# A change to a kernel

A Trainium2 kernel in Tile for eight cores. Each change is traced through the code before it is run; then its result is given, and at the end why.

## The inputs

From the reference program:

~~~python
kernel_name = 'mk_xattn_ffn_d1_seqx_r2_340537'
~~~

The reference program's inputs, by name, type and shape, before any split over the cores:

~~~text
x: bfloat16 [8, 512, 2048]
ctx_4096: bfloat16 [8, 512, 2048]
L0_ffn_W: bfloat16 [2048, 2048]
L0_ffn_bias: bfloat16 [2048]
L0_ffn_A: bfloat16 [16, 16, 2048]
L0_ffn_Bf: bfloat16 [16, 2048, 16]
L0_ffn_coeffs: bfloat16 [16]
L0_ffn_scales: bfloat16 [16]
~~~

## The kernel

This version passes the check below.

~~~python
import numpy as np
import concourse.bass as bass
import concourse.tile as tile
from concourse import mybir
from concourse.libnrt import (
    PhysicalAddress,
    get_dma_mask_from_physical,
    logical_to_physical_core_id,
)
BF = mybir.dt.bfloat16
FH = mybir.dt.float16
F32 = mybir.dt.float32
OP = mybir.AluOpType
ACT = mybir.ActivationFunctionType
ENG = mybir.EngineType
GROUPS = [list(range(8))]
P = 128
CORES = ("core_a", "core_b", "hbm")
def input_shard_spec():
    return {
        "x": (CORES, None, None),
        "ctx_4096": (CORES, None, None),
        "L0_ffn_W": (CORES, None),
        "L0_ffn_Bf": (None, CORES, None),
    }
def _bases():
    s = 1 / np.sqrt(512.0)
    ks = np.concatenate([[256], np.arange(1, 256)])[None, :]
    cyc, odd = 2 * np.pi * ks / 512, 2 * np.pi * (2 * np.arange(256)[None, :] + 1) / 1024
    j = np.arange(256)[:, None]
    h = np.where(j == 0, 0.5, 1.0)
    FC, FS, NC, NS = (s * f(w * (j - 255.5)) for w in (cyc, odd) for f in (np.cos, np.sin))
    KC, KS, KN, KM = (s * f(w * j) * h for w in (cyc, odd) for f in (np.cos, np.sin))
    FC[:, 0] = 0
    KS[:, 0] = 0
    KS[0, 0] = 0.5
    dc = np.zeros((256, 128))
    dc[:, 0] = h[:, 0] / 1024
    last = np.zeros((128, 128))
    last[0, 0] = 0.5
    wr = np.where(ks.T == 256, 1.0, 2.0)
    t = np.arange(256)[None, :] + 0.5
    IC, IS = wr * np.cos(cyc.T * t), -wr * np.sin(cyc.T * t)
    IC[0] = 0
    HC, HS = np.cos(odd.T * t), -np.sin(odd.T * t)
    fold = lambda m: m.reshape(2, 128, -1).transpose(1, 0, 2).reshape(128, -1)
    fwd = np.concatenate([fold(m) for m in (FC, FS, KC, KS, dc)] + [last] + [fold(m) for m in (KN, KM, NC, NS)], 1)
    GC = IC / 2
    GC[0] = 1
    inv = np.concatenate([fold(m) for m in (IC, IS, GC, IS / 2, HC, HS)], 1)
    eye = np.eye(128)
    eyes = np.concatenate([eye, eye, eye, -eye], 1)
    return (a.astype(np.float16) for a in (fwd, inv, eyes))
def kernel(tc, ins, outs):
    nc = tc.nc
    x, ctx = ins["x"], ins["ctx_4096"]
    W, A, Bf = ins["L0_ffn_W"], ins["L0_ffn_A"], ins["L0_ffn_Bf"]
    out = outs[0]
    fwd_np, inv_np, eyes_np = _bases()
    fwd_d = nc.inline_tensor(fwd_np, name="fwd_basis")
    inv_d = nc.inline_tensor(inv_np, name="inv_basis")
    eyes_d = nc.inline_tensor(eyes_np, name="eyes")
    NFW = fwd_np.shape[1]
    land = nc.dram_tensor("land", [3, 7, P * 1024], BF)
    turned = nc.dram_tensor("turned", [512, 2048], FH)
    from contextlib import ExitStack
    with ExitStack() as es:
        pool = lambda name, bufs=1, **k: es.enter_context(tc.sbuf_pool(name=name, bufs=bufs, **k))
        const = pool("const")
        keep = pool("keep")
        small = pool("small", 4)
        mids = ExitStack()
        mpool = lambda name, bufs: mids.enter_context(tc.sbuf_pool(name=name, bufs=bufs))
        mid, dbl, tri, quad = mpool("mid", 1), mpool("dbl", 2), mpool("tri", 3), mpool("quad", 4)
        ps = es.enter_context(tc.psum_pool(name="ps", bufs=2))
        xt = keep.tile([P, 4, 2048], BF, name="xt")
        x2 = xt[:].bitcast(FH)
        wall = keep.tile([P, 8, 16, 256], FH, name="wall")
        wmine = keep.tile([P, 16, 256], FH, name="wmine")
        fwd = const.tile([P, NFW], FH, name="fwd")
        inv = const.tile([P, 6, 2, 256], FH, name="inv")
        eyes = const.tile([P, 512], FH, name="eyes")
        vl = const.tile([P, 2048], BF, name="vl")
        eyeb = const.tile([P, P], BF, name="eyeb")
        bt = const.tile([P, 2, 256], FH, name="bt")
        eps = const.tile([P, 1], F32, name="eps")
        junk = const.tile([P, 1], F32, name="junk")
        avg = const.tile([P, P], FH, name="avg")
        xi = const.tile([P, 2], mybir.dt.int32, name="xi")
        ki = const.tile([P, 2, 4], mybir.dt.int32, name="ki")
        mv1 = const.tile([P, 4, 2], F32, name="mv1")
        rs1 = const.tile([P, 4], F32, name="rs1")
        wa = wall[:, 0:2].rearrange("p a j o -> p (a j o)").bitcast(BF).rearrange("p (i d) -> p i d", i=4)
        mrow = wall[:, 3, 0, :]
        jk = wall[:, 2, 0:8].rearrange("p j o -> p (j o)")
        tt, ts = nc.vector.tensor_tensor, nc.vector.tensor_scalar
        at = bass.IndirectOffsetOnAxis
        order, first_order = ExitStack(), ExitStack()
        order.enter_context(tc.manual_schedule(engines={ENG.PE, ENG.Activation, ENG.DVE}))
        first_order.enter_context(tc.manual_schedule(engines={ENG.Pool, ENG.SP}))
        nc.vector.memset(eps[:], 1e-5)
        nc.vector.memset(avg[:], -1 / 2048.0)
        nc.scalar.activation(junk[:], eps[:], ACT.Sqrt)
        nc.gpsimd.iota(xi[:], pattern=[[-P, 2]], base=511, channel_multiplier=-1)
        for j in range(2):
            nc.sync.dma_start(out=xt[:, j, :], in_=x[0, j * P : (j + 1) * P, :])
            last_x = nc.gpsimd.indirect_dma_start(out=xt[:, 2 + j, :], out_offset=None, in_=x[0], in_offset=at(ap=xi[:, j : j + 1], axis=0))
        nc.gpsimd.iota(ki[:], pattern=[[-P * 4, 2], [1, 4]], base=1020, channel_multiplier=-4)
        kts = []
        def load_ctx(c):
            kt = dbl.tile([P, 4, 512], BF, name="kt")
            first = nc.sync.dma_start(out=kt[:, 0:2, :], in_=ctx[0, 255:511, c * 512 : (c + 1) * 512].rearrange("(j p) f -> p j f", p=P))
            for j in range(2):
                nc.gpsimd.indirect_dma_start(
                    out=kt[:, 2 + j, :],
                    out_offset=None,
                    in_=ctx[0].rearrange("r (c f) -> (r c) f", c=4),
                    in_offset=at(ap=ki[:, j, c : c + 1], axis=0),
                )
            nc.sync.dma_start(out=vl[:, c * 512 : (c + 1) * 512], in_=ctx[0, 511, c * 512 : (c + 1) * 512].partition_broadcast(P))
            kts.append(kt)
            return first
        load_ctx(0)
        nc.gpsimd.dma_start(out=fwd[:, 0:2432], in_=fwd_d[:, 0:2432])
        nc.gpsimd.dma_start(out=inv[:, 0:2], in_=inv_d[:, 0:1024].rearrange("p (m t f) -> p m t f", m=2, t=2))
        tc.add_manual_dep(
            load_ctx(1).ins,
            last_x.ins.name,
            mybir.DependencyInfo(mybir.DependencyClass.Sync, mybir.DependencyReason.DATA),
            reason="x first",
        )
        nc.gpsimd.dma_start(out=fwd[:, 2432:NFW], in_=fwd_d[:, 2432:NFW])
        bfl = wall[:, 3, 2:4, :].bitcast(BF)
        cw = small.tile([P, 2, 2], BF, name="cw", bufs=1)
        wv = small.tile([P, 2], F32, name="wv", bufs=1)
        def load_weights():
            nc.sync.dma_start(out=eyes[:], in_=eyes_d[:, :])
            nc.sync.dma_start(out=wa[:, 0:2, :], in_=W[:, :].rearrange("(h p) d -> p h d", p=P))
            for h in range(2):
                nc.sync.dma_start(
                    out=bfl[:, h, :].rearrange("p (e r) -> p e r", e=16),
                    in_=Bf[:, h * P : (h + 1) * P, :].rearrange("e o r -> o e r"),
                )
                for i, nm in enumerate(("L0_ffn_coeffs", "L0_ffn_scales")):
                    src = ins[nm][h * 8 : (h + 1) * 8].unsqueeze(1).unsqueeze(2).to_broadcast([8, 16, 1])
                    nc.sync.dma_start(out=cw[:, h, i : i + 1], in_=src)
            nc.sync.dma_start(out=wa[:, 2:4, :], in_=A[:, :, :].rearrange("e r d -> (e r) d").rearrange("(h p) d -> p h d", p=P))
            nc.sync.dma_start(out=inv[:, 2:6], in_=inv_d[:, 1024:3072].rearrange("p (m t f) -> p m t f", m=4, t=2))
        FC, FS, KC, KS, KN, KM, NC, NS = range(8)
        fb = lambda m, t, f: fwd[:, m * 512 + (m >= 4) * 384 + t * 256 + f * P :][:, 0:P]
        IC, IS, GC, GS, HC, HS = range(6)
        vl2 = vl[:].bitcast(FH)
        def dft(dst, m, src, extra=(), tag="a"):
            for f in range(2):
                out = ps.tile([P, 512], F32, name="dftps", tag=tag, bufs=4 if tag == "a" else 2)
                mms = [(fb(m, t, f), src[:, t, :]) for t in range(2)] + (list(extra) if f == 0 else [])
                for i, (a, b) in enumerate(mms):
                    nc.tensor.matmul(out[:], lhsT=a, rhs=b, start=(i == 0), stop=(i == len(mms) - 1))
                nc.scalar.copy(dst[:, f, :], out[:])
        KF, K, QF, Q, S = ([None] * 4 for _ in range(5))
        def k_fold(c, eng, parts=range(3)):
            cs = slice(c * 512, (c + 1) * 512)
            kt = kts[c]
            if 0 in parts:
                KF[c] = dbl.tile([P, 2, 512], FH, name="ke"), kt[:, 0:2, :].bitcast(FH)
            ke, ko = KF[c]
            if 0 in parts:
                eng.tensor_tensor(out=ke[:], in0=kt[:, 0:2, :], in1=kt[:, 2:4, :], op=OP.add)
            if 1 in parts:
                eng.tensor_tensor(out=ko, in0=kt[:, 0:2, :], in1=kt[:, 2:4, :], op=OP.subtract)
                if c:
                    eng.tensor_copy(ko[0:1, 0, :], vl2[0:1, cs])
            if 2 in parts:
                eng.tensor_tensor(out=ke[:], in0=ke[:], in1=vl2[:, cs].unsqueeze(1).to_broadcast([P, 2, 512]), op=OP.subtract)
        def k_cyc(c, parts=(0, 1)):
            ke, ko = KF[c]
            if 0 in parts:
                K[c] = tri.tile([P, 4, 512], FH, name="kc"), tri.tile([P, 4, 512], FH, name="ks")
                dft(K[c][0][:, 0:2], KC, ke)
            if 1 in parts:
                const_part = [(fwd[:, 2048 + t * P : 2176 + t * P], ke[:, t, :]) for t in range(2)]
                if c == 0:
                    const_part.append((fwd[0:1, 2304:2432], vl2[0:1, 0:512]))
                dft(K[c][1][:, 0:2], KS, ko, const_part)
        def k_odd(c):
            (ke, ko), (kc, ks) = KF[c], K[c]
            dft(kc[:, 2:4], KN, ke)
            dft(ks[:, 2:4], KM, ko)
        def q_norm(c, later=False):
            cs = slice(c * 512, (c + 1) * 512)
            xn = dbl.tile([P, 4, 512], FH, name="xn")
            QF[c] = dbl.tile([P, 2, 512], FH, name="qe"), xn
            def tile(j):
                ts(out=xn[:, j, :], in0=xt[:, j, cs], scalar1=mv1[:, j, 0:1], scalar2=rs1[:, j : j + 1], op0=OP.subtract, op1=OP.mult)
            parts = [lambda j=j: tile(j) for j in range(4)]
            if later:
                return parts
            for f in parts:
                f()
        def q_pair(c):
            qe, xn = QF[c]
            tt(out=qe[:], in0=xn[:, 0:2, :], in1=xn[:, 2:4, :], op=OP.add)
            tt(out=xn[:, 0:2, :], in0=xn[:, 0:2, :], in1=xn[:, 2:4, :], op=OP.subtract)
        def q_dft(c):
            qe, qo = QF[c]
            Q[c] = qc, qs = mid.tile([P, 2, 512], FH, name="qc"), mid.tile([P, 2, 512], FH, name="qs")
            dft(qc[:], FC, qe)
            dft(qs[:], FS, qo[:, 0:2, :])
        def cross(c, meanwhile=()):
            (qc, qs), (kc, ks) = Q[c], K[c]
            S[c] = s = mid.tile([P, 2, 2, 512], FH, name="S")
            tt(out=s[:, 0], in0=qc[:], in1=kc[:, 0:2], op=OP.mult)
            for f in meanwhile[:2]:
                f()
            tt(out=s[:, 1], in0=qs[:], in1=kc[:, 0:2], op=OP.mult)
            for f in meanwhile[2:]:
                f()
            tt(out=qc[:], in0=qc[:], in1=ks[:, 0:2], op=OP.mult)
            tt(out=qs[:], in0=qs[:], in1=ks[:, 0:2], op=OP.mult)
            tt(out=s[:, 1], in0=qc[:], in1=s[:, 1], op=OP.subtract)
            tt(out=s[:, 0], in0=s[:, 0], in1=qs[:], op=OP.add)
        scs, eos = {}, {}
        def corr(c, ct):
            cp = ps.tile([P, 2, 256], F32, name="cp", tag="corr")
            for m in range(2):
                for f in range(2):
                    nc.tensor.matmul(cp[:, m, :], lhsT=S[c][:, m, f, ct * P : (ct + 1) * P], rhs=inv[:, IC + m, f, :], start=(f == 0), stop=(f == 1))
            eo = dbl.tile([P, 2, 256], F32, name="eo")
            nc.scalar.copy(eo[:], cp[:])
            eos[c, ct] = eo
        def corr_sum(c, ct, eng=nc.gpsimd):
            eo = eos[c, ct]
            sc = quad.tile([P, 2, 257], F32, name="sc")
            scs[c, ct] = sc
            flat = sc[:].rearrange("p a b -> p (a b)")
            pool_tt = eng.tensor_tensor
            pool_tt(out=flat[:, 1:256], in0=eo[:, 0, 0:255], in1=eo[:, 1, 0:255], op=OP.add)
            pool_tt(out=flat[:, 257:512], in0=eo[:, 0, 1:256], in1=eo[:, 1, 1:256], op=OP.subtract)
            pool_tt(out=flat[:, 512:513], in0=eo[:, 0, 255:256], in1=eo[:, 1, 255:256], op=OP.add)
            pool_tt(out=flat[:, 0:1], in0=eo[:, 0, 0:1], in1=eo[:, 1, 0:1], op=OP.subtract)
        wns = {}
        def top(c, cts):
            m8 = [small.tile([P, 2, 8], F32, name=nm) for nm in ("m8", "n8")]
            nm = small.tile([P, 2, 2], F32, name="nm")
            ws = []
            for i, ct in enumerate(cts):
                ex = quad.tile([P, 2, 256], FH, name="ex")
                rest = dbl.tile([P, 2, 256], F32, name="rest")
                wns[c, ct] = ex, nm[:, 1, i : i + 1]
                ws.append((i, scs[c, ct][:, :, 0:256], ex, rest))
            for i, cp, ex, rest in ws:
                nc.vector.max(out=m8[0][:, i, :], in_=cp)
            ts(out=nm[:, 0, :], in0=m8[0][:, :, 0], scalar1=-1.0, scalar2=None, op0=OP.mult)
            for i, cp, ex, rest in ws:
                nc.scalar.activation(ex[:], cp, ACT.Exp, bias=nm[:, 0, i : i + 1], scale=1.0)
            for i, cp, ex, rest in ws:
                nc.vector.match_replace(out=rest[:], in_to_replace=m8[0][:, i, :], in_values=cp, imm_value=-3.0e38)
            for i, cp, ex, rest in ws:
                nc.vector.max(out=m8[1][:, i, :], in_=rest[:])
            for i, cp, ex, rest in ws:
                nc.vector.scalar_tensor_tensor(out=ex[:], in0=cp, scalar=m8[1][:, i, 3:4], in1=ex[:], op0=OP.is_ge, op1=OP.mult, accum_out=nm[:, 1, i : i + 1])
            nc.vector.reciprocal(nm[:, 1, :], nm[:, 1, :])
        def top_scale(c, ct, eng=None):
            ex, nm = wns[c, ct]
            if eng:
                eng.tensor_scalar(out=ex[:], in0=ex[:], scalar1=nm, scalar2=None, op0=OP.mult)
            else:
                nc.scalar.mul(ex[:], ex[:], nm)
        WF = [None] * 4
        def w_fold(c, ct):
            if ct == 0:
                WF[c] = mid.tile([P, 4, 512], FH, name="wf")
            wn = wns[c, ct][0]
            wp = ps.tile([P, 4, P], F32, name="wp", tag="corr")
            for t in range(2):
                o2 = wp[:, 2 * t : 2 * t + 2, :]
                for h in range(2):
                    nc.tensor.matmul(o2, lhsT=wn[:, h, t * P : (t + 1) * P], rhs=eyes[:, h * 256 : (h + 1) * 256], start=(h == 0), stop=(h == 1))
            nc.scalar.copy(WF[c][:, :, ct * P : (ct + 1) * P], wp[:])
        WS = [None] * 4
        def w_dft(c, parts=range(4)):
            wfr = WF[c][:].rearrange("p (t e) c -> p e t c", e=2)
            if 0 in parts:
                new = (lambda nm: mid.tile([P, 4, 512], FH, name=nm)) if c != 2 else (lambda nm: dbl.tile([P, 4, 512], FH, name="xn"))
                WS[c] = new("wc"), new("ws")
            wc, ws = WS[c]
            other = "a" if c < 3 else "conv"
            for i in parts:
                cs = slice(i // 2 * 2, i // 2 * 2 + 2)
                dft((wc, ws)[i % 2][:, cs], (FC, FS, NC, NS)[i], wfr[:, i % 2], tag=other if i % 2 else "a")
        PR = [None] * 4
        def conv_mul(c):
            (kc, ks), (wc, ws) = K[c], WS[c]
            pr = mid.tile([P, 4, 512], FH, name="pr")[:] if c < 3 else mid.tile([P, 2, 2, 512], FH, name="S")[:].rearrange("p a b f -> p (a b) f")
            PR[c] = pr, kc
            for h in (slice(0, 4),) if c < 3 else (slice(0, 2), slice(2, 4)):
                tt(out=pr[:, h], in0=kc[:, h], in1=wc[:, h], op=OP.mult)
                tt(out=kc[:, h], in0=kc[:, h], in1=ws[:, h], op=OP.mult)
                tt(out=wc[:, h], in0=ks[:, h], in1=wc[:, h], op=OP.mult)
                tt(out=ws[:, h], in0=ks[:, h], in1=ws[:, h], op=OP.mult)
                tt(out=kc[:, h], in0=kc[:, h], in1=wc[:, h], op=OP.subtract)
                tt(out=pr[:, h], in0=pr[:, h], in1=ws[:, h], op=OP.add)
        def const_slot(c):
            nc.scalar.copy(PR[c][0][0:1, 0, :], K[c][1][0:1, 0, :])
        cvs, evs, uvs = {}, {}, {}
        def conv(c, i):
            t, o = divmod(i, 2)
            re, im = PR[c]
            cv = cvs[c, i] = ps.tile([P, 512], F32, name="cv", tag="conv")
            g, h = ((HS, im), (GC, re)) if o == 0 else ((HC, re), (GS, im))
            mms = [(inv[:, m, f, t * P : (t + 1) * P], src[:, f + (2 if m >= HC else 0), :]) for m, src in (g, h) for f in (1, 0)]
            for k, (a, b) in enumerate(mms):
                nc.tensor.matmul(cv[:], lhsT=a, rhs=b, start=(k == 0), stop=(k == len(mms) - 1))
        def conv_out(c, i, eng=None):
            t, o = divmod(i, 2)
            if o == 0:
                evs[c, t] = mid.tile([P, 2, 512], FH, name="ev")
            ev = evs[c, t]
            nc.scalar.copy(ev[:, o, :], cvs[c, i][:])
            if o == 1:
                eng = eng or nc.gpsimd
                uv = uvs[c, t] = mid.tile([P, 2, 512], FH, name="uv")
                eng.tensor_tensor(out=uv[:, 0, :], in0=ev[:, 0, :], in1=ev[:, 1, :], op=OP.add)
                eng.tensor_tensor(out=uv[:, 1, :], in0=ev[:, 0, :], in1=ev[:, 1, :], op=OP.subtract)
        def residual(c, t, eng):
            both = slice(t, t + 3, 2)
            cs = slice(c * 512, (c + 1) * 512)
            eng.tensor_tensor(out=x2[:, both, cs], in0=uvs[c, t][:], in1=xt[:, both, cs], op=OP.add)
        def w_small():
            for g in range(2):
                pt = ps.tile([P, 2, P], BF, name="pt", tag="conv")
                for h in range(2):
                    nc.tensor.transpose(pt[:, h, :], bfl[:, h, g * P : (g + 1) * P], eyeb[:])
                nc.scalar.mul(bt[:, g, :].rearrange("p (h q) -> p h q", h=2), pt[:], wv[:, g : g + 1])
        def w_eff(j):
            pw = ps.tile([P, 2, 256], F32, name="pw", tag="conv")
            for k in range(2):
                ds = slice((j + k) * P, (j + k + 1) * P)
                for g in range(2):
                    nc.tensor.matmul(pw[:, k, :], lhsT=wa[:, 2 + g, ds], rhs=bt[:, g, :], start=(g == 0), stop=False)
                for h in range(2):
                    nc.tensor.matmul(pw[:, k, h * P : (h + 1) * P], lhsT=wa[:, h, ds], rhs=eyes[:, 0:P], start=False, stop=(h == 1))
            nc.scalar.copy(wmine[:, j : j + 2, :], pw[:])
        def w_centre():
            pm = ps.tile([P, 256], F32, name="pm", tag="conv")
            for j in range(16):
                nc.tensor.matmul(pm[:], lhsT=avg[:], rhs=wmine[:, j, :], start=(j == 0), stop=(j == 15))
            return lambda: nc.scalar.copy(mrow, pm[:])
        def w_subtract(j, eng):
            eng.tensor_tensor(out=wmine[:, j : j + 4, :], in0=wmine[:, j : j + 4, :], in1=mrow.unsqueeze(1).to_broadcast([P, 4, 256]), op=OP.add)
        gathers = ExitStack()
        def w_gather():
            cc = gathers.enter_context(tc.collective(replica_groups=GROUPS, shared_outs=[wall[:]], sems=1))
            inc = cc.remote_dma_broadcast_einops(
                wall[:].rearrange("p r j o -> p r (j o)"),
                wmine[:].rearrange("p j o -> p (j o)"),
                remote_sem=cc.sems[0],
                repeat="R p f -> S p R f",
            )
            return lambda: cc.wait_inc(cc.sems[0], inc, acquire=[wall[:]])
        xT = lambda l: wmine[:, (l % 2) * 8 : (l % 2) * 8 + 8, :].rearrange("p a (b q) -> p (a b) q", b=2)
        def transp(l, j0, n):
            tp = ps.tile([P, n, P], FH, name="tp", tag="corr")
            for j in range(n):
                nc.tensor.transpose(tp[:, j, :], x2[:, l, (j0 + j) * P : (j0 + j + 1) * P], eyes[:, 0:P])
            nc.scalar.copy(xT(l)[:, j0 : j0 + n, :], tp[:])
        new_fp = lambda n=1024: [ps.tile([P, 512], F32, name="fp", tag="a", bufs=4) for _ in range(-(-n // 512))]
        def turn(c, t):
            rows = turned[384 - t * P : 512 - t * P, c * 512 : (c + 1) * 512]
            nc.sync.dma_start(out=rows, in_=x2[:, 2 + t, c * 512 : (c + 1) * 512])
            if c == 3:
                nc.gpsimd.indirect_dma_start(out=x2[:, 2 + t, :], out_offset=None, in_=turned[:, :], in_offset=at(ap=xi[:, t : t + 1], axis=0))
        def ffn(fp, l, o0, js, n=1024):
            w = min(n, 512)
            for o in range(0, n, 512):
                r = (o0 + o) // 256
                for j in js:
                    nc.tensor.matmul(
                        fp[o // 512][:, 0:w].rearrange("p (r o) -> p r o", o=256),
                        lhsT=xT(l)[:, j, :],
                        rhs=wall[:, r : r + w // 256, j, :],
                        start=(j == 0),
                        stop=(j == 15),
                    )
        def double_last(c, eng=None):
            cs = slice(c * 512, (c + 1) * 512)
            if eng:
                eng.tensor_scalar(out=vl2[:, cs], in0=vl[:, cs], scalar1=2.0, scalar2=None, op0=OP.mult)
            else:
                nc.scalar.mul(vl2[:, cs], vl[:, cs], 2.0)
        double_last(0)
        sm = small.tile([P, 2], F32, name="sm")
        nc.scalar.activation(jk, xt[:, 2, :], ACT.Square, accum_out=sm[:, 1:2])
        nc.scalar.activation(jk, xt[:, 2, :], ACT.Identity, accum_out=sm[:, 0:1])
        load_weights()
        for j in (0, 1, 3):
            st = small.tile([P, 4, 6], F32, name="st")
            for c in range(4):
                nc.vector.bn_stats(out=st[:, c, :], in_=xt[:, j, c * 512 : (c + 1) * 512])
            nc.vector.bn_aggr(out=mv1[:, j, :], in_=st[:])
        ts(out=sm[:], in0=sm[:], scalar1=1 / 2048.0, scalar2=None, op0=OP.mult)
        nc.vector.tensor_copy(mv1[:, 2, 0:1], sm[:, 0:1])
        tt(out=mv1[:, 2, 1:2], in0=sm[:, 0:1], in1=sm[:, 0:1], op=OP.mult)
        tt(out=mv1[:, 2, 1:2], in0=sm[:, 1:2], in1=mv1[:, 2, 1:2], op=OP.subtract)
        nc.scalar.activation(rs1[:], mv1[:, :, 1], ACT.Sqrt, bias=eps[:], scale=1.0)
        nc.scalar.activation(junk[:], eps[:], ACT.Exp)
        for part in (0, 2, 1):
            k_fold(0, nc.gpsimd, [part])
        nc.vector.reciprocal(rs1[:], rs1[:])
        q_norm(0)
        q_pair(0)
        warm = ps.tile([P, 512], F32, name="warm", tag="conv")
        for i in range(32):
            nc.tensor.matmul(warm[:], lhsT=avg[:], rhs=xt[:, i // 12, (i % 4) * 512 : (i % 4 + 1) * 512], start=True, stop=True)
        k_cyc(0, [0])
        q_dft(0)
        k_cyc(0, [1])
        double_last(1)
        k_fold(1, nc.gpsimd)
        cross(0, q_norm(1, True))
        q_pair(1)
        k_odd(0)
        corr(0, 0)
        corr_sum(0, 0, nc.vector)
        corr(0, 1)
        corr_sum(0, 1)
        load_ctx(2)
        nc.vector.tensor_copy(eyeb[:], eyes[:, 0:P])
        tt(out=wv[:], in0=cw[:, :, 0], in1=cw[:, :, 1], op=OP.mult)
        q_dft(1)
        top(0, (0, 1))
        k_cyc(1)
        corr(0, 2)
        corr_sum(0, 2)
        corr(0, 3)
        corr_sum(0, 3)
        def two(f, c, i, *a):
            f(c, i, *a)
            f(c, i + 1, *a)
        w_small()
        k_odd(1)
        double_last(2, nc.vector)
        k_fold(2, nc.gpsimd)
        for j in range(0, 10, 2):
            w_eff(j)
        two(top_scale, 0, 0, nc.vector)
        for j in range(10, 16, 2):
            w_eff(j)
        cross(1)
        two(corr, 1, 0)
        two(corr_sum, 1, 0)
        load_ctx(3)
        q_norm(2)
        q_pair(2)
        top(0, (2, 3))
        two(w_fold, 0, 0)
        q_dft(2)
        two(corr, 1, 2)
        two(corr_sum, 1, 2)
        mean_out = w_centre()
        top(1, (0, 1))
        double_last(3)
        two(top_scale, 0, 2)
        mean_out()
        for j in range(0, 16, 4):
            w_subtract(j, nc.vector if j == 12 else nc.gpsimd)
        gathered = w_gather()
        k_fold(3, nc.gpsimd)
        k_cyc(2)
        two(w_fold, 0, 2)
        w_dft(0)
        two(top_scale, 1, 0)
        two(w_fold, 1, 0)
        cross(2)
        two(corr, 2, 0)
        two(corr_sum, 2, 0)
        q_norm(3)
        q_pair(3)
        k_odd(2)
        conv_mul(0)
        const_slot(0)
        two(conv, 0, 0)
        two(conv_out, 0, 0)
        top(1, (2, 3))
        q_dft(3)
        two(corr, 2, 2)
        two(corr_sum, 2, 2)
        residual(0, 0, nc.gpsimd)
        turn(0, 0)
        two(conv, 0, 2)
        top(2, (0, 1))
        two(top_scale, 1, 2)
        k_cyc(3)
        two(w_fold, 1, 2)
        two(conv_out, 0, 2)
        residual(0, 1, nc.gpsimd)
        turn(0, 1)
        two(top_scale, 2, 0)
        w_dft(1, [0, 1])
        cross(3)
        top(2, (2, 3))
        w_dft(1, [2, 3])
        gathered()
        gathers.close()
        fps = [new_fp()]
        transp(0, 0, 4)
        two(w_fold, 2, 0)
        two(corr, 3, 0)
        two(corr_sum, 3, 0)
        two(top_scale, 2, 2)
        ffn(fps[0], 0, 0, range(4))
        two(corr, 3, 2)
        two(corr_sum, 3, 2)
        two(w_fold, 2, 2)
        conv_mul(1)
        w_dft(2, [0, 1])
        top(3, (0, 1))
        w_dft(2, [2, 3])
        const_slot(1)
        two(conv, 1, 0)
        two(conv_out, 1, 0)
        residual(1, 0, nc.gpsimd)
        turn(1, 0)
        top(3, (2, 3))
        k_odd(3)
        two(top_scale, 3, 0, nc.vector)
        two(top_scale, 3, 2, nc.vector)
        two(conv, 1, 2)
        two(conv_out, 1, 2)
        residual(1, 1, nc.gpsimd)
        turn(1, 1)
        conv_mul(2)
        two(w_fold, 3, 0)
        two(w_fold, 3, 2)
        w_dft(3)
        transp(0, 4, 4)
        const_slot(2)
        two(conv, 2, 0)
        two(conv_out, 2, 0)
        nc.scalar.activation(junk[:], wns[3, 3][1], ACT.Sqrt)
        ffn(fps[0], 0, 0, range(4, 8))
        residual(2, 0, nc.gpsimd)
        turn(2, 0)
        conv_mul(3)
        two(conv, 2, 2)
        first_order.close()
        bias = vl
        nc.sync.dma_start(out=bias[:], in_=ins["L0_ffn_bias"][:].partition_broadcast(P))
        stats = {}
        def rstd2(l, cs):
            if l not in stats:
                stats[l] = small.tile([P, 4, 6], F32, name="st2"), small.tile([P, 4], F32, name="mv2")
            st, mv = stats[l]
            for c in cs:
                nc.vector.bn_stats(out=st[:, c, :], in_=x2[:, l, c * 512 : (c + 1) * 512])
            if 3 in cs:
                nc.vector.bn_aggr(out=mv[:, 0:2], in_=st[:])
                nc.scalar.activation(mv[:, 3:4], mv[:, 1:2], ACT.Sqrt, bias=eps[:], scale=1.0)
                nc.vector.reciprocal(mv[:, 3:4], mv[:, 3:4])
        def add_bias(l, c0, n):
            cs = slice(c0 * 512, (c0 + n) * 512)
            tt(out=x2[:, l, cs], in0=x2[:, l, cs], in1=bias[:, cs], op=OP.add)
        pieces = [(l, o0, 1024) for l in range(2) for o0 in (0, 1024)] + [(2, 0, 512), (2, 512, 512), (2, 1024, 512), (2, 1536, 512), (3, 0, 512), (3, 512, 512), (3, 1024, 512), (3, 1536, 256), (3, 1792, 256)]
        def finish(ob, k, fp):
            l, o0, n = pieces[k]
            for o in range(0, n, 512):
                w = min(n, 512)
                nc.vector.scalar_tensor_tensor(
                    out=ob[:, o : o + w],
                    in0=fp[o // 512][:, 0:w],
                    scalar=stats[l][1][:, 3:4],
                    in1=x2[:, l, o0 + o : o0 + o + w],
                    op0=OP.mult,
                    op1=OP.add,
                )
        rstd2(0, range(2))
        rstd2(1, range(2))
        conv_out(2, 2)
        conv_out(2, 3, nc.vector)
        residual(2, 1, nc.vector)
        turn(2, 1)
        fps.append(new_fp())
        ffn(fps[1], 0, 1024, range(4))
        const_slot(3)
        two(conv, 3, 0)
        transp(0, 8, 4)
        ffn(fps[1], 0, 1024, range(4, 8))
        ffn(fps[0], 0, 0, range(8, 12))
        ffn(fps[1], 0, 1024, range(8, 12))
        conv_out(3, 0)
        conv_out(3, 1, nc.vector)
        residual(3, 0, nc.vector)
        turn(3, 0)
        rstd2(0, range(2, 4))
        two(conv, 3, 2)
        transp(0, 12, 4)
        add_bias(0, 0, 4)
        conv_out(3, 2)
        conv_out(3, 3, nc.vector)
        residual(3, 1, nc.vector)
        turn(3, 1)
        ffn(fps[0], 0, 0, range(12, 16))
        ob0 = fwd[:, 0:1024].bitcast(BF)
        finish(ob0, 0, fps[0])
        transp(1, 0, 8)
        rstd2(1, [2])
        mids.close()
        fin = pool("fin", 1, reuse_waits="tile")
        lands = []
        for k, (l, o0, n) in enumerate(pieces):
            if k < 3:
                lands.append(land[k].rearrange("r (p o) -> p r o", p=P))
            else:
                lands.append(fin.tile([P, 7, n], BF, name=f"land{k}")[:])
        def finish_cols(cc, k, fp):
            l, o0, n = pieces[k]
            os_ = slice(o0, o0 + n)
            if k == 0:
                ob = ob0
            else:
                ob = fin.tile([P, 1024], BF, name="ob", bufs=4)[:]
                finish(ob, k, fp)
            row = (0, 128, 384, 256)[l]
            ls = slice(row, row + P)
            ld = lands[k]
            for arm in tc.SwitchCoreId([ENG.Pool, ENG.SP], n=128):
                r = arm.logical % 8
                base = arm.logical - r
                phys = lambda q: logical_to_physical_core_id(base + q, arm.node_id_4, trn_type="TRN2")
                if r == 0:
                    if k == 0:
                        cc.wait_entry_barrier(synchronizes=[land[:]] + lands[3:])
                    tot = sum(bin(get_dma_mask_from_physical(phys(q), arm.pa.phys)).count("1") for q in range(1, 8))
                    nc.sync.dma_start(out=out[0, ls, os_], in_=ob[:, 0:n])
                    cc.wait_inc(cc.sems[k], tot, acquire=[ld])
                    nc.sync.dma_start(out=out[1:8, ls, os_].rearrange("r p o -> p r o"), in_=ld)
                else:
                    dp = PhysicalAddress.from_phys(phys(0), node_id=arm.node_id_4)
                    cc.remote_dma(
                        ld[:, r - 1, :],
                        ob[:, 0:n],
                        remote_sem=cc.sems[k],
                        pid=dp.pnc,
                        routing_id=dp.rid,
                        dma_engine_mask=get_dma_mask_from_physical(arm.pa.phys, dp.phys),
                    )
        with tc.collective(replica_groups=GROUPS, shared_outs=[land[:]] + lands[3:], sems=len(pieces)) as cc:
            for k, (l, o0, n) in enumerate(pieces):
                if k == 2:
                    rstd2(1, [3])
                    add_bias(1, 0, 4)
                if l == 0:
                    fp = fps[k]
                    if k == 1:
                        ffn(fp, l, o0, range(12, 16))
                        transp(1, 8, 8)
                else:
                    fp = new_fp(n)
                    ffn(fp, l, o0, range(16), n)
                if o0 == 0 and l in (1, 2):
                    transp(l + 1, 0, 8)
                    transp(l + 1, 8, 8)
                finish_cols(cc, k, fp)
                if o0 == 0 and l in (1, 2):
                    rstd2(l + 1, range(4))
                    add_bias(l + 1, 0, 4)
        order.close()
~~~

## The check

Each version is built for the chip and then run in the instruction-level simulator with its race detector on. The run must end, and the outputs must be finite and agree with the reference within bounds. A version can fail by a data race, a semaphore race, a deadlock, NaN or inf, wrong values, a read of memory that it has not written, or a refusal by the build. The simulator fills memory that was never written with NaN and refuses most reads of bytes that still belong to an earlier tile. Tile gives a tile its slot at its first write; tiles of one tag take their slots in the order in which the code first writes them, while other ready work may be reordered; a deadlock over slots is found when the kernel is built. The race detector takes semaphore waits and drains, with what follows from them, as order. Queue order serves between TensorE's matmuls and transposes, except in the row-tile case below; on another engine it does not order a compute instruction's write after an earlier compute instruction's read, whatever the distance. It also counts as data races, when nothing orders them, two engines on one PSUM bank and 32-partition quadrant, reads included; two matmuls from different row tiles of one tiling mode into one bank and quadrant; and two Pool instructions in which different Q7 cores both read or both write the same 16 partitions, the cores being counted from each operand's start partition. A wait on an engine's compute instruction covers its earlier compute instructions. Most reads of SBUF or PSUM bytes last written under another tensor's name are refused, padding included.

## Change 1, to the kernel above

~~~diff
--- before.py
+++ after.py
@@ -271,7 +271,7 @@
             if ct == 0:
                 WF[c] = mid.tile([P, 4, 512], FH, name="wf")
             wn = wns[c, ct][0]
-            wp = ps.tile([P, 4, P], F32, name="wp", tag="corr")
+            wp = ps.tile([P, 4, P], F32, name="wp", tag="corr" if (c, ct) < (2, 2) else "a", bufs=2 if (c, ct) < (2, 2) else 4)
             for t in range(2):
                 o2 = wp[:, 2 * t : 2 * t + 2, :]
                 for h in range(2):
@@ -360,11 +360,11 @@
             return lambda: cc.wait_inc(cc.sems[0], inc, acquire=[wall[:]])
         xT = lambda l: wmine[:, (l % 2) * 8 : (l % 2) * 8 + 8, :].rearrange("p a (b q) -> p (a b) q", b=2)
         def transp(l, j0, n):
-            tp = ps.tile([P, n, P], FH, name="tp", tag="corr")
+            tp = ps.tile([P, n, P], FH, name="tp", tag="conv")
             for j in range(n):
                 nc.tensor.transpose(tp[:, j, :], x2[:, l, (j0 + j) * P : (j0 + j + 1) * P], eyes[:, 0:P])
             nc.scalar.copy(xT(l)[:, j0 : j0 + n, :], tp[:])
-        new_fp = lambda n=1024: [ps.tile([P, 512], F32, name="fp", tag="a", bufs=4) for _ in range(-(-n // 512))]
+        new_fp = lambda n=1024, tag="a": [ps.tile([P, 512], F32, name="fp", tag=tag, bufs=4 if tag == "a" else 2) for _ in range(-(-n // 512))]
         def turn(c, t):
             rows = turned[384 - t * P : 512 - t * P, c * 512 : (c + 1) * 512]
             nc.sync.dma_start(out=rows, in_=x2[:, 2 + t, c * 512 : (c + 1) * 512])
@@ -509,20 +509,23 @@
         two(corr_sum, 3, 0)
         two(top_scale, 2, 2)
         ffn(fps[0], 0, 0, range(4))
+        k_odd(3)
         two(corr, 3, 2)
         two(corr_sum, 3, 2)
         two(w_fold, 2, 2)
         conv_mul(1)
-        w_dft(2, [0, 1])
+        const_slot(1)
+        fps.append(new_fp(tag="corr"))
+        ffn(fps[1], 0, 1024, range(4))
         top(3, (0, 1))
-        w_dft(2, [2, 3])
-        const_slot(1)
+        w_dft(2, [0])
         two(conv, 1, 0)
         two(conv_out, 1, 0)
         residual(1, 0, nc.gpsimd)
         turn(1, 0)
+        w_dft(2, [1])
         top(3, (2, 3))
-        k_odd(3)
+        w_dft(2, [2, 3])
         two(top_scale, 3, 0, nc.vector)
         two(top_scale, 3, 2, nc.vector)
         two(conv, 1, 2)
@@ -579,8 +582,6 @@
         conv_out(2, 3, nc.vector)
         residual(2, 1, nc.vector)
         turn(2, 1)
-        fps.append(new_fp())
-        ffn(fps[1], 0, 1024, range(4))
         const_slot(3)
         two(conv, 3, 0)
         transp(0, 8, 4)
~~~

### Trace

1. The hunks in order.
 - `w_fold`: `wp` ([P,4,128] F32, one bank) goes to tag "a" from (c, ct) = (2,2) onwards, with bufs 4; earlier calls stay on "corr".
 - `transp`: `tp` moves from "corr" to "conv".
 - `new_fp` gains a `tag` argument.
 - Mid-section: `k_odd(3)` and `const_slot(1)` move earlier; `fps[1]` is made early on "corr" with its first 4 j-steps; `w_dft(2)` is split into [0], [1], [2, 3].
 - The late creation of `fps[1]` and its `range(4)` call are removed.

2. PSUM budget. Tags are "a" 4, "corr" 2 and "conv" 2, each slot at most 2 KiB. That is 8 banks, all of PSUM, and no slot count changes. No new space is needed, and there is no spare bank.

3. Does anything still need "corr" after `fps[1]` takes both slots? Its first write is `ffn(fps[1], 0, 1024, range(4))`, after `two(corr, 3, 2)` and `two(w_fold, 2, 2)`. Later `w_fold` calls, (3,0) to (3,3), use "a", and `transp` uses "conv". The earlier corr tiles are drained by `nc.scalar.copy(eo[:], cp[:])`, which precedes on ACT. Nothing asks for "corr" again before `finish` with k=1, so this closes.

4. Is tag "a" enough? `fps[0]` holds 2 of 4 from `ffn(fps[0], 0, 0, range(4))`. The other 2 rotate through `dft` and `wp`, each emptied by the `nc.scalar.copy` printed straight after its matmuls. `fps[1]` no longer takes 2 of them. No cycle here.

5. Moved work. `k_odd(3)` reads `KF[3]` and writes `kc[:, 2:4]` of `K[3]`, both present since `k_cyc(3)`. `const_slot(1)` still follows `conv_mul(1)` and precedes `two(conv, 1, 0)`. In `w_dft(2, [0])` both `WS[2]` tiles are created; [1] then writes `ws`. All four parts precede `conv_mul(2)`. The first `ffn(fps[1])` step reads `xT(0)` columns 0 to 3, written by `transp(0, 0, 4)` earlier, and `wall` after `gathered()`. Accumulation j = 0..15 stays in order: 0–3, 4–8, 8–12, then 12–16 in the k == 1 branch. Values hold.

6. `tp` on "conv": for each call, are both conv slots free or freed by earlier ACT work?
 - `transp(0, 0, 4)`: the last conv tiles were cv(0,2) and cv(0,3), drained by `two(conv_out, 0, 2)` before it. Free.
 - `transp(0, 4, 4)`: follows `two(conv_out, 1, 2)` and `w_dft(3)`, whose conv-tagged `dft` tiles have their copies already printed. Free.
 - `transp(0, 8, 4)`: the printed sequence is `two(conv, 3, 0)`, `transp(0, 8, 4)`, three `ffn` calls, then `conv_out(3, 0)` and `conv_out(3, 1, nc.vector)`. At the transpose, cv(3,0) and cv(3,1) are both in the two slots and not yet read.

7. Follow that third case. PE order: matmuls of cv(3,0), matmuls of cv(3,1), then the transposes into `tp`. The first transpose needs a conv slot; the oldest is cv(3,0)'s, released only after `nc.scalar.copy(ev[:, o, :], cvs[c, i][:])` for (3,0). Even in `conv_out(3, 1, nc.vector)` that copy is on ACT, as `eng` alters only the later adds.
 ACT order: `nc.scalar.copy(xT(l)[:, j0 : j0 + n, :], tp[:])` for `transp(0, 8, 4)` is written before the copy in `conv_out(3, 0)`. So the release stands behind a copy that waits for the transposes, and the transposes wait for the release.

8. Could scheduling swap the two ACT copies? `order.enter_context(tc.manual_schedule(engines={ENG.PE, ENG.Activation, ENG.DVE}))` fixes ACT and PE to the written order, and `order.close()` is the kernel's last line. `first_order.close()` frees only Pool and SP. The Trainium skill's PSUM page also describes ScalarE's queue as strict FIFO, so the later copy cannot pass the waiting one. Could the pool give a third slot? `tp` has no `bufs` of its own, so the pool's `bufs=2` holds, and the other six banks belong to other tags. The cycle stands.

9. Remaining calls: `two(conv, 3, 2)` then `transp(0, 12, 4)` before `conv_out(3, 2)` repeats the same cycle. `transp(1, 0, 8)` and later ones come after all conv tiles are drained, so they are harmless.

10. Forecast: the tag "conv" is oversubscribed at `transp(0, 8, 4)`, with PE waiting on ACT and ACT on PE, on every schedule the fixed order allows. It involves slot allocation, so the build should report it as a deadlock before any run. No race or wrong value found in the other hunks would be met earlier.

Verdict before the run: it deadlocks (chance of passing: 3 in 100).

### Result

The version deadlocked.

~~~text
concourse.bass_interp.DeadlockException: Deadlock detected!
Tile tp_1483 (needed by I-1484, InstMatmult from kernel.py::365) is waiting for a slot of tag 'conv' of pool 'ps' (bufs=2); all of that tag's slots are held by cv_1473, cv_1478.
If the tiles on a line above must be live at the same time, raise bufs= for their tag or give some of them another tag.
Core 0, ins I-1485, InstMatmult from kernel.py::365 deadlocked waiting for instruction I-1484, InstMatmult from kernel.py::365 to start in instruction I-1485
Core 0, ins I-1486, InstMatmult from kernel.py::365 deadlocked waiting for instruction I-1485, InstMatmult from kernel.py::365 to start in instruction I-1486
Core 0, ins I-1488, InstTensorCopy from kernel.py::366 deadlocked waiting for instruction I-1487, InstMatmult from kernel.py::365 to complete in instruction I-1488
Core 0, ins I-1488, InstTensorCopy from kernel.py::366 deadlocked waiting for instruction I-1484, InstMatmult from kernel.py::365 to complete in instruction I-1488
Core 0, ins I-1488, InstTensorCopy from kernel.py::366 deadlocked waiting for instruction I-1486, InstMatmult 
~~~

## Trying a fix

Step 7 found this fault: `tp_1483`, needed by I-1484, waits while `cv_1473` and `cv_1478` hold both "conv" slots. Step 9's `transp(0, 12, 4)` repeats it. Tag "a" serves both: `fps[0]` holds two of its four slots, and each other tile there is already drained.

~~~diff
--- before.py
+++ after.py
@@ -361,5 +361,5 @@
         xT = lambda l: wmine[:, (l % 2) * 8 : (l % 2) * 8 + 8, :].rearrange("p a (b q) -> p (a b) q", b=2)
         def transp(l, j0, n):
-            tp = ps.tile([P, n, P], FH, name="tp", tag="conv")
+            tp = ps.tile([P, n, P], FH, name="tp", tag="a", bufs=4)
             for j in range(n):
                 nc.tensor.transpose(tp[:, j, :], x2[:, l, (j0 + j) * P : (j0 + j + 1) * P], eyes[:, 0:P])
~~~

The transposes no longer need a slot behind an unread `cv`, so both cycles close. PSUM stays at 4 + 2 + 2 = 8 banks. On "a", `fps[0]` or a later `fp` pair leaves two slots, and every `tp` is copied out before the next request behind it. `fps[1]` stays on "corr", which nobody else then requests. The remaining risk is a fault in the moved `fps[1]`, `k_odd(3)` or `w_dft(2)` work that the deadlock hid; none shows on recount. Chance of passing: 90 in 100.

The patched version passed the check.

The run confirms that the deadlock is gone and that no second fault lay behind it in the check; the patched version was not run on a chip. The patch cures the fault for the check. The transposes' slot waits move from "conv" to "a", where each waits on a release that is written earlier. It gives up one line's part of the change, `tp` on "conv"; the transposes now share "a" with `dft`, `wp` and `fp`. No run tested the other hunks alone.

## Why change 1 failed

The deciding rule is that a tile's first write waits for a slot of its tag, and that `manual_schedule` keeps PE and Activation in written order until `order.close()`. Here the copy that frees a slot and the copy that reads `tp` are both on Activation, so the freeing one must be written first. The rule comes from the code, the description of the check and the message. Before the change `two(conv, 3, 0)`, `transp(0, 8, 4)` and `conv_out(3, 0)` stood in the same order, but `tp` was on "corr", separate from `cv`.

On a chip. The build stops while the instructions are being ordered, so no program exists and nothing reaches a chip.

The trace in hindsight. Steps 6 and 7 decided it, by walking the `tp` calls against the undrained `cv` tiles; step 8 closed the escape by the manual order.

One slip, in step 5: "0–3, 4–8, 8–12, then 12–16" should be 0–3, 4–7, 8–11, 12–15; the conclusion that the order holds is unaffected.

Step 9's second cycle, at `transp(0, 12, 4)`, was not reached in the failing run, and the patched version removes it too. The patched version keeps the other hunks and passes, so the conclusions of steps 3 to 5 stand for the simulator, though step 4's count for "a" now has to include `tp`.

To carry over. When a PSUM tile is moved to another tag under a fixed engine order, list for each call which tiles of the new tag are still undrained. If they hold every slot, check that the instruction that frees one does not wait for the new tile, through data or through its engine's written order. When one engine makes both copies, the freeing copy must be written before the new tile's own copy.
